# A change to a kernel

A Trainium2 kernel in raw Bass. Each change is traced through the code before it is run; then its result is given, and at the end why.

## The inputs

From the reference program:

~~~python
kernel_name = 'mk_seq_preln_d1_jaxref_r8_2adf8d'
~~~

The reference program's inputs, by name, type and shape:

~~~text
L0_attn_x: float32 [32, 256, 128]
L0_attn_w_in: float32 [384, 128]
L0_attn_b_in: float32 [384]
L0_attn_w_out: float32 [128, 128]
L0_attn_b_out: float32 [128]
L0_ffn_gate_w: float32 [16, 128]
L0_ffn_e_bias: float32 [16]
L0_ffn_gate_proj: float32 [16, 64, 128]
L0_ffn_up_proj: float32 [16, 64, 128]
L0_ffn_down_proj: float32 [16, 128, 64]
L0_ffn_shared_gate_w: float32 [64, 128]
L0_ffn_shared_up_w: float32 [64, 128]
L0_ffn_shared_down_w: float32 [128, 64]
~~~

## The kernel

This version passes the check below. Parts that the changes do not touch are left out, as marked.

~~~python
import math
import concourse.bass as bass
from concourse import mybir
from contextlib import ExitStack
FP32 = mybir.dt.float32
F32R = mybir.dt.float32r
BF16 = mybir.dt.bfloat16
FP16 = mybir.dt.float16
ALU = mybir.AluOpType
ACT = mybir.ActivationFunctionType
AX = mybir.AxisListType
EPS = 1e-5
MASKED = -1e30
MAX_UNIT = 1024.0
def build_block(nc, x, w_in, b_in, w_out, b_out, gate_w, e_bias, gate_proj, up_proj, down_proj,
                sh_gate, sh_up, sh_down, out):
    P = 128
    B, S, E = x.shape
    H, HD = 16, 8
    NE, I = gate_proj.shape[0], gate_proj.shape[1]
    TOK = 2 * S
    NT = TOK // P
    STEPS = B * S // TOK
# ... lines 24 to 38 left out
    for bank, blocks in enumerate(KEY_BANKS):
        at = 0
        for n in blocks:
            width = min(WIN, KB * (n + 1))
            KEYWIN[n] = (bank, at, KB * (n + 1) - width, width)
# ... lines 44 to 47 left out
    NCH = sum(CHUNKS)
    x_t = x.rearrange("b s e -> (b s) e").rearrange("(i t p) e -> i p t e", p=P, t=NT)
    out_t = out.rearrange("b s e -> (b s) e").rearrange("(i t p) e -> i p t e", p=P, t=NT)
    x1_d = nc.dram_tensor("x1_scratch", [STEPS, P, NT * E], FP32).ap()
    hl_d = nc.dram_tensor("qk_scratch", [2, 4, P, TOK], FP16).ap()
    wt_d = nc.dram_tensor("weight_scratch", [2, NE, TOK], FP32).ap()
    mx_d = nc.dram_tensor("max_scratch", [2, P, KB], FP16).ap()
    ctx = ExitStack()
    with ctx:
        def sb(name, shape, dt):
            return ctx.enter_context(nc.sbuf_tensor(name, shape, dt))
        def pb(name, shape, dt):
            return ctx.enter_context(nc.psum_tensor(name, shape, dt))
        def sem(name):
            return ctx.enter_context(nc.semaphore(name))
        ident = sb("ident", [P, P], FP32)
        repeat = sb("repeat", [P, P], BF16)
        edges = sb("edges", [P, 2, KB], BF16)
        headrow = sb("headrow", [P, C], FP32)
        repeat2 = sb("repeat2", [P, 2, TB], BF16)
        edges2 = sb("edges2", [P, 2, TB], BF16)
        eps = sb("eps", [P, NT], FP32)
        minus_half = sb("minus_half", [P, NT], FP32)
        wraw = sb("wraw", [P, 4, E], FP32)
        wT = sb("wT", [P, 4, P], FP32)
        bnat = sb("bnat", [P, 2], FP32)
        brow = sb("brow", [2, P], FP32)
        bqk = sb("bqk", [P, 2], FP32)
        bv = sb("bv", [P, 1], FP32)
        bvB = sb("bvB", [P, P], FP32)
        boB = sb("boB", [P, E], FP32)
        cvec = sb("cvec", [P, E], FP32)
        xin = [sb(f"xin{p}", [P, NT, E], FP32) for p in range(2)]
        stats = sb("stats", [P, NT, 6], FP32)
        meanvar = sb("meanvar", [P, NT, 2], FP32)
        veps = sb("veps", [P, NT], FP32)
        rstd = sb("rstd", [P, NT], FP32)
        xcent = sb("xcent", [P, NT, E], FP32)
        xhat = sb("xhat", [P, NT, E], FP32)
        xres = [sb(f"xres{p}", [P, NT, E], FP32) for p in range(2)]
        xT = sb("xT", [P, TOK], FP32)
        hl = sb("hl", [P, 2, 2, TOK], FP16)
        qdiag = sb("qdiag", [P, 2 * NB, C, KB], FP16)
        stacks = [sb(f"stacks{p}", [P, NE // 2 * TOK], FP32) for p in range(2)]
        qkstack = [t[:, 0:2 * G * TOK // 2].bitcast(FP16).rearrange("p (n g t) -> p n g t", n=2, g=G) for t in stacks]
        vdiag = [t[:, 2 * G * TOK // 2:NE // 2 * TOK].rearrange("p (n k) -> p n k", k=32) for t in stacks]
        spread = [t[:, :].rearrange("p (n t) -> p n t", t=TOK) for t in stacks]
        chunkmax = sb("chunkmax", [P, G, NCH], FP32)
        rowmax = sb("rowmax", [P, G, NB], FP32)
        rowmax16 = sb("rowmax16", [P, G * NB], FP16)
        rowmaxT = [sb(f"rowmaxT{b}", [P, KB], FP16) for b in range(2)]
        probs = [sb(f"probs{n}", [P, 512], FP32) for n in range(PAIRS)]
        tails = [sb(f"tails{n}", [P, 4 * TB], FP32) for n in range(2)]
        attT = sb("attT", [P, 2 * S], FP32)
        rden = sb("rden", [P, 2 * G * C], FP32)
        att = sb("att", [P, 2, P], FP32)
        attTn = sb("attTn", [P, 2 * P], FP32)
        x1 = [sb(f"x1_{p}", [P, NT, E], FP32) for p in range(2)]
        NP = NE // 2
        TOPK, SCALING = 4, 2.5
        CUT = -1.0
        DVE_OPS = 24
        UNIT = (1.0 + math.exp(-CUT)) / 2.0
        FILLER, TAKEN = -3e38, 3e38
        wgu_raw = sb("wgu_raw", [P, 2 * NP, E], FP32)
        wsh_raw = sb("wsh_raw", [P, E], FP32)
        wr_raw = sb("wr_raw", [NE, E], FP32)
        wd_raw = sb("wd_raw", [P, NE, I], FP32)
        wds_raw = sb("wds_raw", [P, I], FP32)
        bias = sb("bias", [P, NE], FP32)
        whigh = sb("whigh", [P, 2 * NP + 1, P], F32R)
        wlow = sb("wlow", [P, 2 * NP + 1, P], F32R)
        wrt = sb("wrt", [P, 2, NE], F32R)
        WHOLE = ()
        SPLIT = [p for p in range(NP) if p not in WHOLE]
        wd_high = sb("wd_high", [P, NP, E], F32R)
        wd_low = sb("wd_low", [P, NP, E], F32R)
        wd = sb("wd", [P, max(1, len(WHOLE)), E], FP32)
        product_high = [sb(f"product_high{n}", [P, TOK], F32R) for n in range(3)]
        product_low = [sb(f"product_low{n}", [P, TOK], F32R) for n in range(3)]
# ... lines 128 to 134 stand in the diff
        tanh_over = sb("tanh_over", [P, NT, NE], FP32)
        choice_copy = sb("choice_copy", [P, NT, NE], FP32)
        pair_sums = sb("pair_sums", [P, NT * 4, 6], FP32)
        group = sb("group", [P, NT, 4], FP32)
        later = sb("later", [P, 4, 4], FP32)
        at_least = sb("at_least", [P, NT, 4, 4], FP32)
        beats = sb("beats", [P, NT, 4, 4], FP32)
        wins = sb("wins", [P, NT, 4], FP32)
        masked0 = sb("masked0", [P, NT, NE + 8 - TOPK], FP32)
        needles = sb("needles", [P, NT, 8], FP32)
# ... lines 145 to 151 stand in the diff
        weightQ = [sb(f"weightQ{p}", [P, NE * NT], FP32) for p in range(2)]
        silu = [probs[n][:, :] for n in (0, 1)]
        weighted = [probs[n][:, :] for n in (2, 3)]
        inter = [probs[n][:, :] for n in (4, 5, 6)]
        assert (NP + 1) % 3 == 0
        yT = probs[7][:, :]
        result = [sb(f"result{p}", [P, NT, E], FP32) for p in range(2)]
        ps_max2 = pb("ps_max", [P, 2, 512], FP32)
        ps_max = [ps_max2[:, n, :] for n in range(2)]
        ps_sc2 = pb("ps_sc", [P, 2, 512], FP32)
        ps_sc = [ps_sc2[:, n, :] for n in range(2)]
        ps_att = pb("ps_att", [P, 512], FP32)
        ps_a = pb("ps_a", [P, 512], FP32)
        ps_b = pb("ps_b", [P, 512], FP32)
        ps_c = pb("ps_c", [P, 512], FP32)
        product = ps_b[:, :]
        ROUTE = NT * 2 * NE
        score = ps_a[:, 0:NT * NE].rearrange("p (t n) -> p t n", t=NT)
        choice = ps_a[:, NT * NE:2 * NT * NE].rearrange("p (t n) -> p t n", t=NT)
        silu_below = ps_a[:, ROUTE:ROUTE + NT * NE].rearrange("p (t n) -> p t n", t=NT)
# ... lines 172 to 177 stand in the diff
        brow_ready = sem("brow_ready")
        bqk_done = sem("bqk_done")
        bqk_ready = sem("bqk_ready")
        b_loaded = sem("b_loaded")
        bo_loaded = sem("bo_loaded")
        const_ready = sem("const_ready")
        ident_ready = sem("ident_ready")
        rows_ready = sem("rows_ready")
        consts_ready = sem("consts_ready")
        ffn_consts_ready = sem("ffn_consts_ready")
        cleared = sem("cleared")
        stacks_copied = sem("stacks_copied")
        rstd_ready = sem("rstd_ready")
        wt_done = sem("wt_done")
        wt_ready = sem("wt_ready")
        bv_ready = sem("bv_ready")
        cvec_done = sem("cvec_done")
        cvec_ready = sem("cvec_ready")
        buffers_ready = [sem(f"buffers_ready{p}") for p in range(2)]
        x_loaded = [sem(f"x_loaded{p}") for p in range(2)]
        pool_chain = sem("pool_chain")
        dve_chain = sem("dve_chain")
        stats_ready = sem("stats_ready")
        dve_passed = sem("dve_passed")
        sp_passed = sem("sp_passed")
        xhat_ready = sem("xhat_ready")
        xres_ready = sem("xres_ready")
        xtr_done = sem("xtr_done")
        xT_ready = sem("xT_ready")
        qk_done = sem("qk_done")
        high_ready = sem("high_ready")
        low_ready = sem("low_ready")
        qdiag_ready = sem("qdiag_ready")
        v_done = sem("v_done")
        vdiag_ready = sem("vdiag_ready")
        split_stored = [sem(f"split_stored{p}") for p in range(2)]
        consts2_ready = sem("consts2_ready")
        qk_loaded = [sem(f"qk_loaded{p}") for p in range(2)]
        max_full = sem("max_full")
        max_free = sem("max_free")
        rowmax_ready = sem("rowmax_ready")
        max_stored = [sem(f"max_stored{b}") for b in range(2)]
        max_loaded = [sem(f"max_loaded{b}") for b in range(2)]
        sc_full = sem("sc_full")
        probs_ready = sem("probs_ready")
        pv_done = sem("pv_done")
        attT_ready = sem("attT_ready")
        att_tr_done = sem("att_tr_done")
        att_ready = sem("att_ready")
        attn_tr_done = sem("attn_tr_done")
        attTn_ready = sem("attTn_ready")
        proj_done = sem("proj_done")
        x1_ready = sem("x1_ready")
        x1_stored = [sem(f"x1_stored{p}") for p in range(2)]
        rm_chain = sem("rm_chain")
        nd_chain = sem("nd_chain")
        ffn_loaded = sem("ffn_loaded")
        fw_done = sem("fw_done")
        fw_high = sem("fw_high")
        fw_low = sem("fw_low")
        xres_loaded = [sem(f"xres_loaded{p}") for p in range(2)]
        xh_ready = sem("xh_ready")
        xl_ready = sem("xl_ready")
        logit_done = sem("logit_done")
        clipped_ready = sem("clipped_ready")
        score_ready = sem("score_ready")
        score_done = sem("score_done")
        share_ready = sem("share_ready")
        weight_ready = sem("weight_ready")
        weightQ_ready = sem("weightQ_ready")
        weight_stored = [sem(f"weight_stored{p}") for p in range(2)]
        spread_loaded = [[sem(f"spread_loaded{p}_{half}") for half in range(2)] for p in range(2)]
        route_dve = sem("route_dve")
        g_done = sem("g_done")
        u_done = sem("u_done")
        silu_ready = sem("silu_ready")
        gated_ready = sem("gated_ready")
        down_done = sem("down_done")
        weighted_ready = sem("weighted_ready")
        product_high_ready = sem("product_high_ready")
# ... lines 258 to 263 left out
        WEIGHT_BANKS = [(("router",), NE), (("sh",), P)] + [(("gu", n), 4 * P) for n in range(0, 2 * NP, 4)]
# ... lines 265 to 295 left out
        def after(engine, semaphore, value):
            if value > 0:
                engine.wait_ge(semaphore, value)
# ... lines 299 to 439 left out
        def _(pool):
# ... lines 441 to 478 left out
            def residual(d):
                if not valid(d):
                    return
                after(pool, x1_ready, 2 * d - 2)
                pool.wait_ge(qdiag_ready, d + 1)
                pool.wait_ge(x_loaded[d % 2], 16 * (d // 2 + 1))
                nc.gpsimd.tensor_tensor(xres[d % 2][:, :, :], xin[d % 2][:, :, :],
                                        cvec[:, :].unsqueeze(1).to_broadcast([P, NT, E]), ALU.add
                                        ).then_inc(xres_ready, 1)
            inverse_deviation(0)
            pool.wait_ge(pool_chain, 2)
            pool.sem_inc(rstd_ready, 1)
            pool.sem_inc(pool_chain, 1)
            nc.gpsimd.memset(repeat[:, :], 0.0).then_inc(const_ready, 1)
            pool.wait_ge(const_ready, made())
            nc.gpsimd.memset(edges[:, :, :], 0.0).then_inc(const_ready, 1)
            pool.wait_ge(const_ready, made())
            for q in range(4):
                rows = slice(32 * q, 32 * q + 32)
                select(repeat[rows, :].rearrange("p (c k) -> p c k", c=C), ALU.not_equal, 0,
                       [[0, C], [-1, KB]], 1.0).then_inc(const_ready, 1)
                pool.wait_ge(const_ready, made())
                select(edges[rows, 0, :], ALU.is_ge, 0, [[1, KB]], MASKED, -1).then_inc(const_ready, 1)
                pool.wait_ge(const_ready, made())
                select(edges[rows, 1, :], ALU.is_ge, 0, [[-1, KB]], MASKED, 1).then_inc(const_ready, 1)
                pool.wait_ge(const_ready, made())
            pool.sem_inc(consts_ready, 1)
            pool.wait_ge(cvec_ready, 1)
            def other_constants():
                nc.gpsimd.memset(repeat2[:, :, :], 0.0).then_inc(const_ready, 1)
                pool.wait_ge(const_ready, made())
                nc.gpsimd.memset(edges2[:, :, :], 0.0).then_inc(const_ready, 1)
                pool.wait_ge(const_ready, made())
                for q in range(2):
                    rows = slice(TB * q, TB * q + TB)
                    select(repeat2[rows, :, :], ALU.not_equal, 0, [[0, 2], [-1, TB]], 1.0).then_inc(const_ready, 1)
                    pool.wait_ge(const_ready, made())
                    select(edges2[rows, 0, :], ALU.is_ge, 0, [[1, TB]], MASKED, -1).then_inc(const_ready, 1)
                    pool.wait_ge(const_ready, made())
                    select(edges2[rows, 1, :], ALU.is_ge, 0, [[-1, TB]], MASKED, 1).then_inc(const_ready, 1)
                    pool.wait_ge(const_ready, made())
                pool.sem_inc(consts2_ready, 1)
            def ffn_constants():
                nc.gpsimd.memset(masked0[:, :, :], FILLER).then_inc(const_ready, 1)
                pool.wait_ge(const_ready, made())
                nc.gpsimd.memset(needles[:, :, :], FILLER).then_inc(const_ready, 1)
                pool.wait_ge(const_ready, made())
                nc.gpsimd.memset(later[:, :, :], 1.0).then_inc(const_ready, 1)
                pool.wait_ge(const_ready, made())
                select(later[:, :, :], ALU.is_ge, -1, [[-1, 4], [1, 4]], 0.0, 0).then_inc(const_ready, 1)
                pool.wait_ge(const_ready, made())
                pool.sem_inc(ffn_consts_ready, 1)
            for i in range(STEPS):
                residual(i)
                if i == 0:
                    other_constants()
                layer_norm(i + 1)
                if i == 0:
                    ffn_constants()
            layer_norm(STEPS + 1)
            layer_norm(STEPS + 2)
            def scale_weight(d):
                if not valid(d):
                    return
                pool.wait_ge(share_ready, d + 1)
                after(pool, weightQ_ready, d)
                nc.gpsimd.tensor_tensor(weight[:, :, :].rearrange("p n t -> p t n"), chosen[:, :, :],
                                        share[:, :].unsqueeze(2).to_broadcast([P, NT, NE]), ALU.mult
                                        ).then_inc(weight_ready, 1)
            def weigh(d, p):
                n = (NP + 1) * d + p
                if p % (NP // 2) == 0:
                    pool.wait_ge(spread_loaded[d % 2][p // (NP // 2)], 32 * (d // 2 + 1))
                pool.wait_ge(silu_ready, n + 1)
                after(pool, gated_ready, n - 1 if p >= 2 else n - 2)
                nc.gpsimd.tensor_tensor(weighted[p % 2], silu[n % 2], spread[d % 2][:, p, :], ALU.mult
                                        ).then_inc(weighted_ready, 1)
            scale_weight(0)
            scale_weight(1)
            for d in range(STEPS):
# ... lines 559 to 571 stand in the diff
                if not valid(d):
                    return
                act.wait_ge(xtr_done, d + 1)
                after(act, qk_done, 2 * d)
                after(act, v_done, 4 * d)
                nc.scalar.copy(xT[:, :], ps_a[:, :]).then_inc(xT_ready, 1)
            def high_part(d, n):
                if not valid(d):
                    return
                after(act, split_stored[1 - d % 2], 32 * ((d + 1) // 2))
                if n == 1:
                    after(act, max_full, 8 * d)
                act.wait_ge(qk_done, 2 * d + n + 1)
                act.wait_ge(bqk_ready, 1)
                nc.scalar.activation(hl[:, 0, n, :], (ps_b, ps_c)[n][:, :], ACT.Identity, bias=bqk[:, n:n + 1]
                                     ).then_inc(high_ready, 1)
            def spread_v(d):
                if not valid(d):
                    return
                act.wait_ge(buffers_ready[d % 2], 1)
                act.wait_ge(v_done, 4 * d + 4)
                after(act, pv_done, 6 * (d - 1))
                src = ps_a[:, :].rearrange("p (t n e d) -> p t n e d", t=NT, n=PAIRS, e=2)
                for a in range(2):
                    for e in range(2):
                        dst = vdiag[d % 2][TB * e:TB * e + TB, :, 16 * e:16 * e + HD]
                        dst = dst.rearrange("p (t a n) d -> p t a n d", a=2, n=PAIRS)
                        last = nc.scalar.copy(dst[:, :, a], src[TB * a:TB * a + TB, :, :, e, :])
                last.then_inc(vdiag_ready, 1)
            def exps(d, u):
                if not valid(d):
                    return
                b, r = u // (C + 1), u % (C + 1)
                after(act, pv_done, 6 * d + 3 * b + (r // 2 - 2 if r < C else 0))
                for s in range(2):
                    act.wait_ge(sc_full, 2 * UNITS * d + 2 * u + s + 1)
                    dst = probs[2 * r + s] if r < C else tails[s]
                    nc.scalar.activation(dst[:, :], ps_sc[s][:, 0:dst.shape[1]], ACT.Exp, scale=SCALE
                                         ).then_inc(probs_ready, 1)
            def take_att(d, b):
                if not valid(d):
                    return
                act.wait_ge(pv_done, 6 * d + 3 * b + 3)
                after(act, att_tr_done, 2 * d + b)
                nc.scalar.copy(attT[:, :], ps_att[:, :]).then_inc(attT_ready, 1)
            def take_attn(d, b):
                if not valid(d):
                    return
                act.wait_ge(attn_tr_done, 2 * d + b + 1)
                after(act, proj_done, 2 * d + b)
                nc.scalar.copy(attTn[:, :], ps_c[:, 0:2 * P]).then_inc(attTn_ready, 1)
            act.wait_ge(wt_done, 1)
            for n in range(2):
                nc.scalar.copy(wT[:, n, :].rearrange("p (r d g) -> p g r d", r=C, d=HD),
                               ps_b[:, n * P:(n + 1) * P].rearrange("p (g r d) -> p g r d", r=C, d=HD))
            nc.scalar.copy(wT[:, 2:4, :].rearrange("p n k -> p (n k)"), ps_b[:, 2 * P:4 * P]).then_inc(wt_ready, 1)
            act.wait_ge(brow_done, 1)
            nc.scalar.copy(brow[:, :].rearrange("p (r d g) -> p g r d", r=C, d=HD),
                           ps_c[0:2, 0:P].rearrange("p (g r d) -> p g r d", r=C, d=HD)).then_inc(brow_ready, 1)
            act.wait_ge(b_loaded, 16 * 2)
            nc.scalar.copy(bvB[:, :], bv[:, 0:1].to_broadcast([P, P])).then_inc(bv_ready, 1)
            act.wait_ge(bqk_done, 1)
            nc.scalar.copy(bqk[:, :], ps_c[:, P:P + 2]).then_inc(bqk_ready, 1)
            def copy_vdiag():
                act.wait_ge(buffers_ready[0], 1)
                nc.scalar.copy(vdiag[1][:, :, :], vdiag[0][:, :, :]).then_inc(buffers_ready[1], 1)
                act.wait_ge(buffers_ready[1], 1)
            def body(i):
                now, prep = i - 1, i
                exps(now, 0)
                take_attn(now - 1, 1)
                exps(now, 1)
                high_part(prep, 0)
                exps(now, 2)
                high_part(prep, 1)
                exps(now, 3)
                exps(now, 4)
                if i == 0:
                    copy_vdiag()
                spread_v(prep)
# ... lines 652 to 668 left out
            def high_x(d):
# ... lines 670 to 674 left out
                nc.scalar.copy(xh[d % 3][:, :], (ps_att if d >= 3 else ps_a)[:, :]).then_inc(xh_ready, 1)
# ... lines 676 to 682 left out
            def silus(d, p):
# ... lines 684 to 688 left out
                elif before >= 0:
                    act.wait_ge(gated_ready, before + 1)
                rows = slice(0, P) if p < NP else slice(0, I)
                nc.scalar.activation(silu[n % 2][rows, :], ps_max[n % 2][rows, :], ACT.Silu).then_inc(silu_ready, 1)
            def high_product(d, p):
# ... lines 694 to 696 left out
                act.wait_ge(gated_ready, n + 1)
# ... lines 698 to 749 left out
        def _(dve):
# ... lines 751 to 879 left out
            def low_x(d):
# ... lines 881 to 883 left out
                tt(xl[d % 3][:, :], (ps_att if d >= 3 else ps_a)[:, :], xh[d % 3][:, :].bitcast(FP32), ALU.subtract
                   ).then_inc(xl_ready, 1)
            def sum_logits(d):
                dve.wait_ge(logit_done, d + 1)
                nc.vector.tensor_reduce(logit[:, :, :],
                                        ps_a[:, 0:NT * 2 * NE].rearrange("p (t a n) -> p t n a", t=NT, a=2),
                                        AX.X, ALU.add).then_inc(route_dve, 1)
            def clip(d):
                dve.wait_ge(route_dve, DVE_OPS * d + 1)
                nc.vector.tensor_scalar(below[:, :, :], logit[:, :, :], CUT, None, ALU.min).then_inc(route_dve, 1)
                nc.vector.tensor_scalar(over[:, :, :], logit[:, :, :], CUT, None, ALU.max).then_inc(clipped_ready, 1)
            def invert(d):
                dve.wait_ge(route_dve, DVE_OPS * d + 2)
                nc.vector.reciprocal(inverse[:, :, :], below[:, :, :]).then_inc(route_dve, 1)
            def choices(d):
                dve.wait_ge(score_ready, d + 1)
                dve.wait_ge(route_dve, DVE_OPS * d + 3)
                tt(silu_below, silu_below, inverse[:, :, :], ALU.mult).then_inc(route_dve, 1)
                dve.wait_ge(route_dve, DVE_OPS * d + 4)
# ... lines 903 to 906 left out
                for dst in (choice, choice_copy):
                    last = nc.vector.scalar_tensor_tensor(out=dst[:, :, :], in0=score[:, :, :], scalar=UNIT,
                                                          in1=bias[:, :].unsqueeze(1).to_broadcast([P, NT, NE]),
                                                          op0=ALU.mult, op1=ALU.add)
                last.then_inc(route_dve, 1)
            def sum_pairs(d):
                e4, copy4 = (c[:, :, :].rearrange(g4, g=4) for c in (choice, choice_copy))
                dve.wait_ge(route_dve, DVE_OPS * d + 5)
# ... lines 915 to 917 left out
            def sum_groups(d):
                dve.wait_ge(route_dve, DVE_OPS * d + 8)
# ... lines 920 to 922 left out
            def compare_groups(d):
                dve.wait_ge(route_dve, DVE_OPS * d + 10)
# ... lines 925 to 928 left out
            def count_wins(d):
                flat = "p t g e -> p t (g e)"
                dve.wait_ge(route_dve, DVE_OPS * d + 11)
# ... lines 932 to 934 left out
                dve.wait_ge(route_dve, DVE_OPS * d + 13)
                tt(at_least[:, :, :, :], exceeds, beats[:, :, :, :], ALU.max).then_inc(route_dve, 1)
                dve.wait_ge(route_dve, DVE_OPS * d + 14)
                nc.vector.tensor_reduce(wins[:, :, :], at_least[:, :, :, :], AX.X, ALU.add).then_inc(route_dve, 1)
            def mask_groups(d):
                dve.wait_ge(route_dve, DVE_OPS * d + 15)
# ... lines 941 to 944 left out
                dve.wait_ge(route_dve, DVE_OPS * d + 16)
                nc.vector.tensor_scalar_add(masked0[:, :, 0:NE], masked, 0.0).then_inc(route_dve, 1)
            def find_best(d):
                dve.wait_ge(route_dve, DVE_OPS * d + 17)
                dve.sem_inc(dve_passed, 1)
                for t in range(NT):
                    last = nc.vector.max(needles[:, t, :], masked0[:, t, 0:NE])
                last.then_inc(route_dve, 1)
            def mark_best(d):
                dve.wait_ge(route_dve, DVE_OPS * d + 18)
                nc.vector.tensor_scalar(needles[:, :, TOPK:8], masked[:, :, 0:8 - TOPK], 0.0, FILLER, ALU.mult, ALU.add
                                        ).then_inc(route_dve, 1)
                dve.wait_ge(route_dve, DVE_OPS * d + 19)
# ... lines 958 to 961 left out
            def choose_experts(d):
                dve.wait_ge(route_dve, DVE_OPS * d + 20)
                tt(picked[:, :, :], replaced[:, :, 0:NE], masked, ALU.not_equal).then_inc(route_dve, 1)
                dve.wait_ge(route_dve, DVE_OPS * d + 21)
                after(dve, weight_ready, d)
                tt(chosen[:, :, :], picked[:, :, :], score[:, :, :], ALU.mult).then_inc(route_dve, 1)
            def shares(d):
                dve.wait_ge(route_dve, DVE_OPS * d + 22)
                nc.vector.tensor_reduce(total[:, :], chosen[:, :, :], AX.X, ALU.add).then_inc(route_dve, 1)
                dve.wait_ge(route_dve, DVE_OPS * d + 23)
                nc.vector.tensor_scalar(total1[:, :], total[:, :], 1e-20 / UNIT, 1.0 / SCALING, ALU.add, ALU.mult
                                        ).then_inc(route_dve, 1)
                dve.wait_ge(route_dve, DVE_OPS * d + 24)
# ... lines 975 to 982 left out
            def gate(d, p):
# ... lines 984 to 992 left out
                tt(dst, weighted[p % 2], ps_sc[n % 2][:, :], ALU.mult).then_inc(gated_ready, 1)
# ... lines 994 to 998 left out
            def gate_shared(d):
# ... lines 1000 to 1002 left out
                tt(inter[NP % 3][0:I, :], silu[n % 2][0:I, :], ps_max[n % 2][I:2 * I, :], ALU.mult
                   ).then_inc(gated_ready, 1)
# ... lines 1005 to 1069 left out
            for d in range(STEPS):
                route, more = d + 2 < STEPS, d + 3 < STEPS
# ... lines 1072 to 1074 left out
                if more:
# ... lines 1076 to 1079 left out
                if more:
                    tile_statistics(STEPS + d + 3, 1)
                low_product(d, 1)
                if more:
# ... lines 1084 to 1125 left out
        def _(pe):
            mm = nc.tensor.matmul
            def transpose_x(d):
# ... lines 1129 to 1132 left out
                for t in range(NT):
                    last = nc.tensor.transpose(ps_a[:, t * P:(t + 1) * P], xhat[:, t, :], ident[:, :])
# ... lines 1135 to 1146 left out
            def project_v(d, t):
# ... lines 1148 to 1150 left out
                mm(ps_a[:, t * P:(t + 1) * P], xT[:, t * P:(t + 1) * P], wT[:, 2, :], start=True, stop=True
# ... lines 1152 to 1167 left out
                              **({"tile_position": pos} if pos else {}))
# ... lines 1169 to 1202 left out
            def mask2(s, cols, edge):
                rows = slice(TB * s, TB * s + TB)
                n = (cols.stop - cols.start) // TB
                return mm(ps_sc[s][:, cols].rearrange("p (n k) -> p n k", n=n),
# ... lines 1207 to 1209 left out
            def scores(d, u):
# ... lines 1211 to 1222 left out
                for at, (jj, m) in enumerate(pieces):
                    q0 = b * S + TB * m
                    for r in range(C):
                        s, e = r // 2, r % 2
                        rows = slice(32 * r, 32 * r + 32)
                        dst = ps_sc[s][TB * e:TB * e + TB, :].rearrange("p (n k) -> p n k", k=TB)
# ... lines 1229 to 1322 left out
                scores(now, 0)
                transpose_att(now - 1, 1)
                project_v(prep, 0)
                score_maxima(now, 7)
                scores(now, 1)
                transpose_attn(now - 1, 1)
                project_qk(prep, 0)
                project_att(now - 1, 1)
                scores(now, 2)
                project_v(prep, 3)
                project_qk(prep, 1)
                scores(now, 3)
                project_v(prep, 1)
                if i == 0:
                    pe.wait_ge(consts_ready, 1)
                score_maxima(prep, 0)
                attend(now, 0, 0)
                scores(now, 4)
                project_v(prep, 2)
                score_maxima(prep, 1)
                scores(now, 5)
                attend(now, 0, 1)
                score_maxima(prep, 2)
                attend_tails(now, 0)
                scores(now, 6)
                transpose_att(now, 0)
                score_maxima(prep, 3)
                scores(now, 7)
                transpose_attn(now, 0)
                attend(now, 1, 0)
                scores(now, 8)
                score_maxima(prep, 4)
                transpose_x(prep + 1)
                project_att(now, 0)
                scores(now, 9)
                score_maxima(prep, 5)
                attend(now, 1, 1)
                attend_tails(now, 1)
                score_maxima(prep, 6)
            def transpose_weight(n):
                what, bank = WEIGHT_BANKS[n][0], ps_max[n % 2]
                if n >= 2:
                    pe.wait_ge(fw_high, n - 1)
                    pe.wait_ge(fw_low, min(n - 1, N_SPLIT))
                if what[0] == "gu":
                    for t in range(4):
                        last = nc.tensor.transpose(bank[:, t * P:(t + 1) * P], wgu_raw[:, what[1] + t, :], ident[:, :])
                elif what[0] == "x":
                    pe.wait_ge(xhat_ready, STEPS + 1 + what[1])
                    for t in range(NT):
                        last = nc.tensor.transpose(bank[:, t * P:(t + 1) * P], xhat[:, t, :], ident[:, :])
                elif what[0] == "sh":
                    last = nc.tensor.transpose(bank[:, 0:P], wsh_raw[:, :], ident[:, :])
                elif what[0] == "router":
                    last = nc.tensor.transpose(bank[:, 0:NE], wr_raw[:, :], ident[0:NE, 0:NE])
                elif what[0] == "down":
                    for t in range(4):
                        n2 = 2 * (what[1] + t)
                        last = nc.tensor.transpose(bank[:, t * P:(t + 1) * P],
                                                   wd_raw[:, n2:n2 + 2, :].rearrange("p e i -> p (e i)"), ident[:, :])
                else:
                    last = nc.tensor.transpose(bank[0:I, 0:E], wds_raw[:, :], ident[:, :])
                last.then_inc(fw_done, 1)
            def transpose_x1(d):
                if not valid(d):
                    return
                pe.wait_ge(xhat_ready, STEPS + d + 1)
                if d == 0:
                    pe.wait_ge(vdiag_ready, STEPS)
                else:
                    pe.wait_ge(xl_ready, max(1, d - 2))
                    after(pe, result_ready, d - 3)
                bank = ps_a if d == 0 else ps_att
                for t in range(NT):
                    last = nc.tensor.transpose(bank[:, t * P:(t + 1) * P], xhat[:, t, :], ident[:, :])
                last.then_inc(xtr_done, 1)
            def route(d):
                if not valid(d):
                    return
                if d in BANK_OF_X:
                    pe.wait_ge(fw_low, BANK_OF_X[d] + 1)
                else:
                    pe.wait_ge(xl_ready, max(1, d - 1))
                after(pe, route_dve, DVE_OPS * (d - 1) + 22)
                for t in range(NT):
                    at = t * 2 * NE
                    cols = slice(t * P, (t + 1) * P)
                    mm(ps_a[:, at:at + 2 * NE], xh[d % 3][:, cols], wrt[:, :, :].rearrange("p a n -> p (a n)"),
                       start=(t == 0), stop=False, skip_group_check=True)
                    last = mm(ps_a[:, at:at + NE], xl[d % 3][:, cols], wrt[:, 0, :],
                              start=False, stop=True, skip_group_check=True)
                last.then_inc(logit_done, 1)
# ... lines 1415 to 1425 stand in the diff
                    last.then_inc(g_done if bank is ps_max else u_done, 1)
            def down(d, p):
                if p == 0:
                    after(pe, yT_ready, d)
                if p < NP:
                    if p in SPLIT:
                        pe.wait_ge(product_low_ready, len(SPLIT) * d + SPLIT.index(p) + 1)
                        mm(ps_c[:, :], wd_high[:, p, :], product_high[p % 3][:, :], start=(p == 0), stop=False)
                        mm(ps_c[:, :], wd_high[:, p, :], product_low[p % 3][:, :], start=False, stop=False)
                        last = mm(ps_c[:, :], wd_low[:, p, :], product_high[p % 3][:, :], start=False, stop=False)
                    else:
                        pe.wait_ge(gated_ready, (NP + 1) * d + p + 1)
                        last = mm(ps_c[:, :], wd[:, WHOLE.index(p), :], inter[p % 3], start=(p == 0), stop=False)
                else:
                    pe.wait_ge(gated_ready, (NP + 1) * (d + 1))
                    last = mm(ps_c[:, :], wds[:, :], inter[p % 3][0:I, :], start=False, stop=True)
                last.then_inc(down_done, 1)
            def transpose_y(d):
                pe.wait_ge(yT_ready, d + 1)
                pe.wait_ge(xl_ready, min(d + 2, STEPS - 2))
                for t in range(NT):
                    last = nc.tensor.transpose(ps_att[:, t * P:(t + 1) * P], yT[:, t * P:(t + 1) * P], ident[:, :])
                last.then_inc(y_tr_done, 1)
            def last(now):
                scores(now, 0)
                transpose_att(now - 1, 1)
                score_maxima(now, 7)
                scores(now, 1)
                transpose_attn(now - 1, 1)
                project_att(now - 1, 1)
                scores(now, 2)
                pe.wait_ge(ffn_loaded, 16 * 8)
                pe.wait_ge(max_free, 8 * STEPS)
                transpose_x1(0)
                transpose_weight(0)
                transpose_weight(1)
                scores(now, 3)
                attend(now, 0, 0)
                scores(now, 4)
                pe.wait_ge(fw_low, 1)
                route(0)
                transpose_weight(2)
                scores(now, 5)
                attend(now, 0, 1)
                attend_tails(now, 0)
                transpose_weight(3)
                scores(now, 6)
                transpose_att(now, 0)
                transpose_weight(4)
                scores(now, 7)
                transpose_attn(now, 0)
                transpose_weight(5)
                attend(now, 1, 0)
                scores(now, 8)
                project_att(now, 0)
                transpose_weight(6)
                scores(now, 9)
                transpose_weight(7)
                attend(now, 1, 1)
                attend_tails(now, 1)
                transpose_weight(8)
                transpose_weight(9)
                route(1)
                transpose_att(now, 1)
                transpose_attn(now, 1)
                project_att(now, 1)
                transpose_weight(10)
            body(0)
            pe.wait_ge(consts2_ready, 1)
            for i in range(1, STEPS):
                body(i)
            last(STEPS - 1)
            pe.wait_ge(x1_ready, 2 * STEPS)
            pe.wait_ge(probs_ready, 2 * UNITS * STEPS)
            pe.wait_ge(fw_high, len(WEIGHT_BANKS))
            pe.wait_ge(fw_low, N_SPLIT)
            for d in range(STEPS):
                for p in range(NP + 1):
                    up(d, p)
                    n = (NP + 1) * d + p - 3
                    if n >= 0:
                        down(n // (NP + 1), n % (NP + 1))
                    if p == 1:
# ... lines 1509 to 1515 stand in the diff
            transpose_y(STEPS - 1)
_INS = ["L0_attn_x", "L0_attn_w_in", "L0_attn_b_in", "L0_attn_w_out", "L0_attn_b_out",
        "L0_ffn_gate_w", "L0_ffn_e_bias", "L0_ffn_gate_proj", "L0_ffn_up_proj", "L0_ffn_down_proj",
        "L0_ffn_shared_gate_w", "L0_ffn_shared_up_w", "L0_ffn_shared_down_w"]
def kernel(**inputs):
    import numpy as _np
    import concourse.bacc as _bacc
    from concourse import mybir as _mybir
    from concourse.bass_utils import run_bass_kernel_spmd as _run
    nc = _bacc.Bacc("TRN2", target_bir_lowering=False, num_devices=1)
    arrays, args = {}, []
    for name in _INS:
        a = _np.ascontiguousarray(inputs[name])
        arrays[f"in_{name}_dram"] = a
        args.append(nc.dram_tensor(f"in_{name}_dram", a.shape, _mybir.dt.from_np(a.dtype), kind="ExternalInput").ap())
    shape = inputs["L0_attn_x"].shape
    args.append(nc.dram_tensor("out_dram", shape, _mybir.dt.float32, kind="ExternalOutput").ap())
    build_block(nc, *args)
    r = _run(nc, [arrays], core_ids=[0])
    return r.results[0]["out_dram"]
~~~

## The check

Each version is built for the chip and then run in the instruction-level simulator with its race detector on. The run must end, and the outputs must be finite and agree with the reference within bounds. A version can fail by a data race, a semaphore race, a deadlock, NaN or inf, wrong values, a read of memory that it has not written, or a refusal by the build. The simulator fills memory that was never written with NaN and refuses most reads of bytes that still belong to an earlier tile.

## Change 1, to the kernel above

~~~diff
--- before.py
+++ after.py
@@ -128,7 +128,6 @@
         wds = sb("wds", [I, E], FP32)
         xh = [sb(f"xh{p}", [P, TOK], F32R) for p in range(3)]
         xl = [sb(f"xl{p}", [P, TOK], F32R) for p in range(3)]
-        logit = sb("logit", [P, NT, NE], FP32)
         below = sb("below", [P, NT, NE], FP32)
         over = sb("over", [P, NT, NE], FP32)
         inverse = sb("inverse", [P, NT, NE], FP32)
@@ -145,7 +144,6 @@
         replaced = sb("replaced", [P, NT, NE + 8 - TOPK], FP32)
         picked = sb("picked", [P, NT, NE], FP32)
         chosen = sb("chosen", [P, NT, NE], FP32)
-        total = sb("total", [P, NT], FP32)
         total1 = sb("total1", [P, NT], FP32)
         share = sb("share", [P, NT], FP32)
         weight = sb("weight", [P, NE, NT], FP32)
@@ -172,6 +170,9 @@
         masked = ps_a[:, ROUTE + NT * NE:ROUTE + 2 * NT * NE].rearrange("p (t n) -> p t n", t=NT)
         exceeds = ps_a[:, ROUTE + 2 * NT * NE:ROUTE + 3 * NT * NE].rearrange("p (t g e) -> p t g e", t=NT, g=4)
         reaches = ps_a[:, ROUTE + 3 * NT * NE:ROUTE + 4 * NT * NE].rearrange("p (t g e) -> p t g e", t=NT, g=4)
+        SPARE = ROUTE + 4 * NT * NE + NT * 4
+        logit = ps_a[:, SPARE:SPARE + NT * NE].rearrange("p (t n) -> p t n", t=NT)
+        total = ps_a[:, SPARE + NT * NE:SPARE + NT * NE + NT]
         rival = ps_a[:, ROUTE + 4 * NT * NE:ROUTE + 4 * NT * NE + NT * 4].rearrange("p (t g) -> p t g", t=NT)
         w_loaded = sem("w_loaded")
         brow_done = sem("brow_done")
@@ -559,13 +560,14 @@
                 more = d + 3 < STEPS
                 for p in range(NP):
                     weigh(d, p)
-                    if p == 1 and more:
+                    if p == 0 and d > 0:
+                        scale_weight(d + 1)
+                    if p == 2 and more:
                         inverse_deviation(STEPS + d + 3)
-                    if p == 2 and more:
+                    if p == 4 and more:
                         centre(STEPS + d + 3)
-                    if p == 3 and more:
+                    if p == 7 and more:
                         normalise(STEPS + d + 3)
-                scale_weight(d + 2)
         @block.scalar
         def _(act):
             def transpose_out(d):
@@ -1415,11 +1417,14 @@
             def up(d, p):
                 n = (NP + 1) * d + p
                 after(pe, silu_ready, n - 1)
-                after(pe, gated_ready, n - 1)
+                if p == 1:
+                    after(pe, gated_ready, n - 1)
                 if p == 0 and d >= 3:
                     pe.wait_ge(xl_ready, d - 1)
                 slot = n % 2
                 for q, bank in ((p, ps_max), (NP + p, ps_sc)) if p < NP else ((2 * NP, ps_max),):
+                    if bank is ps_sc:
+                        after(pe, gated_ready, n - 1)
                     mm(bank[slot][:, :], whigh[:, q, :], xh[d % 3][:, :], start=True, stop=False)
                     mm(bank[slot][:, :], whigh[:, q, :], xl[d % 3][:, :], start=False, stop=False)
                     last = mm(bank[slot][:, :], wlow[:, q, :], xh[d % 3][:, :], start=False, stop=True)
@@ -1509,7 +1514,7 @@
                         route(d + 2)
                     if p == 4 and d > 0:
                         transpose_y(d - 1)
-                    if p == 7:
+                    if p == NP:
                         transpose_x1(d + 3)
             for p in range(NP - 2, NP + 1):
                 down(STEPS - 1, p)
~~~

### Trace

1. The hunks, in order.
- SBUF `logit` [P,NT,NE] and `total` [P,NT] are removed.
- Both names become views of `ps_a`, starting at column `SPARE`.
- Pool step loop: `scale_weight(d + 2)` at the end of a step becomes `scale_weight(d + 1)` after `weigh(d,0)` for d>0. `inverse_deviation`, `centre` and `normalise` move from p = 1, 2, 3 to p = 2, 4, 7.
- `up`: the `gated_ready` wait at the top stays only for p==1. A copy of it stands before the `ps_sc` matmuls.
- `transpose_x1(d + 3)` moves from p==7 to p==NP.

2. Sizes. `ps_a[:, t*P:(t+1)*P]` over NT in 512 columns gives NT=4. `beats` [P,NT,4,4] against `exceeds` of NT*NE columns gives NE=16, so NP=8. ROUTE=128, and the four areas of 64 columns end at 384. `rival` takes 384–399, so SPARE=400. `logit` takes 400–463 and `total` 464–467. All lie inside 512 columns, disjoint from the other views. The space question closes.

3. Operand legality. `sum_logits` reduces `ps_a` columns 0–127 into `logit`: one PSUM input and an fp32 PSUM output. `clip` and `total1` each read one PSUM tensor. `total` is reduced from SBUF `chosen`. The Trainium skill allows VectorE fp32 writes to PSUM and at most one PSUM tensor input, and both limits hold. Each name is written before its read: `logit` by op 1, with `clip` waiting for `DVE_OPS * d + 1`; `total` by the reduce, with the next line waiting for +23.

4. `logit` against ScalarE. Could the activation that makes `silu_below` touch the bank during `clip`? The second `clip` instruction carries `clipped_ready`, and it is the last reader of `logit`. VectorE is a strict FIFO, and the increment comes at completion. The ScalarE lines are left out. `choices` waits for `score_ready` before its first access to `ps_a`, so `logit` adds no later access there.

5. `up` without the general gate wait. ps_max[n%2] was last read for unit n-2. For p<NP that reader is the silu, and `silu_ready >= n-1` covers unit n-2. The shared unit (p=8) is the exception, because `gate_shared` reads `ps_max[n % 2][I:2 * I, :]`. Its slot is next overwritten at n+2, which is p=1 of the next step. There `after(pe, gated_ready, n - 1)` remains: for d=1, p=1, n=10, it waits for 9 gates, units 0 to 8. `ps_sc` of unit n-2 is covered by the copied wait before its matmuls. For n=0 and 1 the earlier `fw_high`, `fw_low` and `probs_ready` waits apply. This hunk closes.

6. Pool order. Does `scale_weight` skip a step? Steps 0 and 1 run before the loop. d=1 gives 2, d=2 gives 3, and d=STEPS-2 gives STEPS-1; the last is invalid and returns. The sequence is unbroken. `choose_experts(d+2)` needs `weight_ready >= d+2`, which is `scale_weight(d+1)` after `weigh(d,0)`. `weigh(d,0)` needs silu of unit 9d and gates only through unit 9d-3, so it does not need that routing to finish first.

7. `normalise` after `weigh(d,7)` needs silu 7 and the gate of unit 5. `transpose_x1(d+3)` now follows `up(d,8)` and `down(d,5)`, so PE can supply those units first. Besides `xhat_ready`, its waits are `result_ready >= d` and `xl_ready >= d+1`. They cover the two earlier users of `ps_att`: `transpose_y(d-1)` at p==4, and x of d+2. Where ScalarE and VectorE call `high_x(d+3)` and `low_x(d+3)` is left out, so a cycle cannot be shown or excluded here. The printed part shows none.

8. `total` in `ps_a` against the next `route`. The order on `route_dve` is: the `chosen` multiply waits for +21 and makes 22; `total` waits for +22 and makes 23; `total1` reads `total` and makes 24. PE's `route(d)` has `after(pe, route_dve, DVE_OPS * (d - 1) + 22)`. In the old code, op 22 was the last access to `ps_a`, since `chosen` reads `score` there and `total` was in SBUF. Now op 23 writes the bank and op 24 reads it. With d=1, `route(1)` may by this wait alone start at 22, while 23 and 24 still touch columns 464–467. With d=2 it may start at 46, while 47 and 48 remain.

9. Do disjoint columns save it? `route` writes columns 0–127 on all 128 partitions, and `total` spans the same partitions. The Trainium skill's page on PSUM says that two engines in one bank × quadrant at once collide even at disjoint columns, and that hardware does not stall. So an order is needed.

10. Does another wait of PE supply that order? In steady state, `route(d+2)` comes under `if p == 1:`, after `up(d,1)`, which waits for gates of step d-1. If `shares(d+1)` precedes `gate_shared(d-1)` on VectorE, that closes the pair; the calls are left out. For d=0, `up(0,1)` has n=1 and `after(..., 0)` waits for nothing, and no `down` has been issued yet (n = -2). `route(2)` then has `route_dve >= 46`, its `fw_low` or `xl_ready` wait, and the waits before the loop: `x1_ready`, `probs_ready`, `fw_high` and `fw_low`. None of those names `shares`.

11. Could those pre-loop waits imply `shares(1)` anyway? Only if VectorE puts its 24 routing operations for step 1 before its last `fw_low` or a later semaphore that PE awaits. `route(1)` is issued near the end of `last`, after `transpose_weight(9)`, with only `transpose_att(now, 1)`, `transpose_attn(now, 1)`, `project_att(now, 1)` and `transpose_weight(10)` left. A whole routing chain ahead of those would be needed. The call order is left out, so this stays possible but unshown. The same holds for `route(1)` against `shares(0)`.

12. Weighing. The views, the `up` waits and the Pool order close. The `high_x` position is a lesser doubt about a hang. The strongest finding is the threshold 22, which exactly fitted the old last access and now stops two accesses short of the `total` traffic in the same bank. The forecast is a PSUM bank conflict between `route` matmuls and the `total` operations, most likely at `route(1)` or `route(2)`. A pass would need hidden VectorE order to cover both.

Verdict before the run: it fails with a data race (chance of passing: 32 in 100).

### Result

The version failed with a data race.

~~~text
PsumBankConflict: PSUM bank conflict (core 0): PE WRITE(ps_a) and the earlier DVE WRITE(ps_a) both use PSUM bank 5, partitions 0-31, and nothing orders them: the earlier instruction is DVE instruction #817 and engine PE is only synchronized with DVE instructions through #816.
Prior Instruction I-5395 : DVE TensorReduce wait:S[route_dve]>=46 out=[dt.float32@ps_a_set+464:[[512, 128], [1, 4]]] in=[dt.float32@chosen_set:[[64, 128], [16, 4], [1, 16]]] op=AluOpType.add axis=AxisListType.X  update:S[route_dve]++1
Current Instruction I-13946 :  PE Matmult wait:S[route_dve]>=46 out=[dt.float32@ps_a_set:[[512, 128], [1, 32]]] in=[dt.float32r@wrt_set:[[32, 128], [1, 32]], dt.float32r@xh2_set:[[512, 128], [1, 128]]] start_tensor_calc=True stop_tensor_calc=False tile_size=(128, 128) tile_position=(0, 0) 
~~~

## Trying a fix

Step 8 found this: DVE #817 (I-5395) writes `total` at `ps_a_set+464` after `route_dve` reaches 46. PE's I-13946 starts `route(2)` on that same count, synchronized only through #816. PE must wait through operation 24, the last to read `total`.

~~~diff
--- before.py
+++ after.py
@@ -1406,5 +1406,5 @@
                 else:
                     pe.wait_ge(xl_ready, max(1, d - 1))
-                after(pe, route_dve, DVE_OPS * (d - 1) + 22)
+                after(pe, route_dve, DVE_OPS * (d - 1) + 24)
                 for t in range(NT):
                     at = t * 2 * NE
~~~

`route(1)` now waits for 24 and `route(2)` for 48, so the write and the read of `total` both finish first; `route(0)` still waits for nothing. Numbers #816 and #817 put the reduce directly behind the multiply, so a cycle through `shares` is unlikely. The next increment needs `logit_done`, so the count stays ordered. The left-out ScalarE accesses to `ps_a` and the later `transpose_x1` could still hide a second fault. Chance of passing: 77 in 100.

The patched version passed the check.

The run confirms that waiting through operation 24 closes the reported pair; the patched version was not run on a chip. The patch cures the fault and adds no order beyond the write and the read of `total`. It gives up only the overlap of `route(d)` with those two operations of step d - 1, and all of change 1 stays. No run tested the hunks of change 1 one by one.

## Why change 1 failed

The deciding rule is from the Trainium skill's page on PSUM: two engines in one bank × quadrant at once collide even at disjoint columns, and hardware does not stall. On a chip, an overlap of the two can therefore raise `PSUM_COLLISION`, with a colliding VectorE write mostly dropped. Before the change `total` lay in SBUF, so the old threshold covered the last routing access to the bank. After it, operation 23 writes `total` in that bank and operation 24 reads it, while `route(d)` still waited only through operation 22.

The trace in hindsight. The forecast was right, and by the real cause. Steps 8 and 9 decided it, and both hold: step 8 compared the threshold with the last accesses, with the right count for d = 2, and step 9 supplied the rule on disjoint columns. The result settles the doubt of steps 10 and 11 for `route(2)`: no other wait supplied the order. `route(1)` did not meet `shares(0)` unordered, since the checker reported the later pair. Steps 4, 7, 10 and 11 rested partly on left-out lines. Step 7's doubt about a hang is settled for the simulator by the patched version, whose only difference from the failing one is the threshold.

To carry over. When a buffer moves from SBUF into a PSUM bank that another engine reuses, recount every semaphore threshold guarding that bank against the first and the last access of the moved buffer in any quadrant that both engines touch, disjoint columns included.
